# A change to a kernel

A Trainium2 kernel in raw Bass. Each change is traced through the code before it is run; then its result is given, and at the end why.

## The inputs

From the reference program:

~~~python
kernel_name = 'mk_gnn_preln_d2_gnn_r64_f4a013'
~~~

The reference program's inputs, by name, type and shape:

~~~text
x: float32 [100000, 48]
src: int32 [50000]
dst: int32 [50000]
edge_attr_40: float32 [50000, 40]
edge_weight: float32 [50000]
node_type_119: int32 [100000]
node_vec: float32 [100000]
L0_gnn_W1: float32 [48, 40]
L0_gnn_b1: float32 [48]
L0_gnn_W2: float32 [48, 48]
L0_gnn_b2: float32 [48]
L0_gnn_emb: float32 [119, 32]
L0_gnn_adaptW: float32 [32, 32]
L0_gnn_gamma: float32 [48]
L0_gnn_beta: float32 [48]
~~~

## The kernel

This version passes the check below. Parts that the changes do not touch are left out, as marked.

~~~python
from contextlib import ExitStack
import concourse.bass as bass
from concourse import mybir
F32 = mybir.dt.float32
I32 = mybir.dt.int32
BF16 = mybir.dt.bfloat16
ALU = mybir.AluOpType
ACT = mybir.ActivationFunctionType
AX = mybir.AxisListType.X
P = 128
N = 100000
H = 48
R = 40
NZ = 119
G = 32
J = 784
NP = P * J
NPACK = 3
JZ = 261
JN = JZ * NPACK
U = 7
C = 392
NB = C // U
E = C * P
GROUPS = (range(0, 4), range(4, 7))
MW = H + 2
JT = 28
NT = J // JT
CUTOFF = 6.0
EPS = 1e-5
PI = 3.141592653589793
ROUND = 12582912.0
assert NP >= N and P * JN >= N and NB % 2 == 0 and JT * NT == J and NT % 2 == 0
CSRC, CDST, ESRC, SPARE, BASE, CUT = range(6)
NF = 6
def in_pairs(eng, n, step, last_two=False):
    for r in range(3):
        step(0, r)
    pairs = (n - 1) // 2 - last_two
    with eng.Fori(1, pairs) as i:
        step(i, 1)
        step(i, 2)
    step(pairs, 1)
    if last_two:
        step(pairs, 2)
        step(pairs, 3)
SETUP = 38
CHAIN_X = 8
CHAIN_Y = 5
CHAIN_D = {"a": 6, "b": 4, "c": 5, 1: 2, 2: 2}
PAIRS = NT // 2
STORES = (3, 2, 1)
def landed(eng, i, r, s_sca):
    chunks = U * (r - 1)
    for q in range(2):
        eng.wait_ge(s_sca[q], (i * U + (chunks + 1 - q) // 2) * 16)
def half(i, r):
    return i + r // 2
def build(nc, xm, src_col, dst_col, w_col, src_row, dst_row, attrT, types, w1T, b1, w2T, b2, embT,
          adaptT, gamma, beta, out):
    ctx = ExitStack()
    with ctx:
        def sb(name, shape, dt=F32):
            return ctx.enter_context(nc.sbuf_tensor(name, shape, dt))
        def ps(name, shape, dt=F32):
            return ctx.enter_context(nc.psum_tensor(name, shape, dt))
        def sem(name):
            return ctx.enter_context(nc.semaphore(name))
        def dram(name, rows, width):
            return nc.dram_tensor(name, [rows, width], F32, kind="Internal").ap()
        sums = [[dram(f"sums{l}_{q}", NP + P, MW if l == 0 else H) for q in range(2)] for l in range(3)]
        gtab = [dram(f"gtab{l}", NP, H) for l in range(2)]
        x1tab = dram("x1tab", NP, H)
# ... lines 74 to 165 left out
        ones = sb("ones", [P, 2 * JT])
        assert 6 * C <= 2 * JT * H and 2 * U * P <= 2 * JT * H
        p_z = ps("p_z", [P, 2, 512])
        p_h = ps("p_h", [H, 512])
# ... lines 170 to 183 left out
        s_set = sem("s_set")
        s_nop = {e: sem(f"s_nop_{e}") for e in ("pool", "act", "dve", "pe", "sp")}
        s_row = [sem(f"s_row{q}") for q in range(2)]
        s_att = [sem(f"s_att{q}") for q in range(2)]
# ... lines 188 to 214 left out
        L = []
# ... lines 216 to 240 left out
        def hold(eng, name, s, v):
            eng.wait_ge(s, v)
            eng.nop().then_inc(s_nop[name], 1)
        def rows_of(table, n, t):
            w = n * table.shape[1]
            return table[0:NP, :].rearrange("(p j) f -> p (j f)", p=P)[:, bass.ds(t * w, w)]
        ZR = 56
        def zero_table(eng, table, done):
            view = table[0:NP, :].rearrange("(p j) f -> p (j f)", p=P)
            w = ZR * table.shape[1]
            for c in range(J // ZR):
                eng.dma_start(view[:, c * w:(c + 1) * w], zero[:, 0:w]).then_inc(done, 16)
            eng.dma_start(table[NP:NP + P, :], zero[:, 0:table.shape[1]]).then_inc(done, 16)
        ZD = 16 * (J // ZR + 1)
        ZS = J // (NB // 2)
        def zero_slice(eng, l, i):
            w = ZS * H
            eng.dma_start(sums[l][1][0:NP, :].rearrange("(p j) f -> p (j f)", p=P)[:, bass.ds(i * w, w)],
                          zero[:, 0:w]).then_inc(s_zeroed[l], 16)
        def pair_of(buf, w):
            return buf[:].rearrange("p q j f -> p (q j f)")[:, 0:2 * JT * w]
        @block.sync
        def _(sp):
            def dense_0():
                def load(i):
                    sp.dma_start(pair_of(dx, H + 1), rows_of(xm, 2 * JT, i)).then_inc(d_x[0][0], 16)
                    sp.dma_start(pair_of(da, MW), rows_of(sums[0][0], 2 * JT, i)).then_inc(d_a[0][0], 16)
                def store(i):
                    hold(sp, "sp", d_made[0], i + 1)
                    o = pair_of(do, H)
                    sp.dma_start(rows_of(gtab[0], 2 * JT, i), o).then_inc(d_out[0][0], 16)
                    sp.dma_start(rows_of(sums[1][0], 2 * JT, i), o).then_inc(d_out[0][0], 16)
                def store_x1(i):
                    hold(sp, "sp", d_y, i * 2 + 2)
                    sp.dma_start(rows_of(x1tab, 2 * JT, i), pair_of(dy, H)).then_inc(d_yout, 16)
                def turn(i):
                    hold(sp, "sp", d_used, i + 1)
                    hold(sp, "sp", d_deg, i * 2 + 2)
                    hold(sp, "sp", d_xb, i * 2 + 2)
                    hold(sp, "sp", d_st, i * 2 + 2)
                    load(i + 1)
                    if not isinstance(i, int):
                        store(i - 1)
                    store_x1(i)
# ... lines 285 to 293 left out
            def dense_12(l):
                def load(i, r):
                    q = r % 2
                    if l == 2:
                        sp.dma_start(pair_of((dh, dc)[q], H), rows_of(x1tab, 2 * JT, i * 2 + r)).then_inc(d_x[l][q], 16)
                    sp.dma_start(pair_of((da, dx)[q], H), rows_of(sums[l][0], 2 * JT, i * 2 + r)).then_inc(d_a[l][q], 16)
                def store(i, r):
                    q = r % 2
                    hold(sp, "sp", d_made[l], i * 2 + r + 1)
                    o = pair_of((do, dy)[q], H)
                    for table in ((gtab[1], sums[2][0]) if l == 1 else (out,)):
                        sp.dma_start(rows_of(table, 2 * JT, i * 2 + r), o).then_inc(d_out[l][q], 16)
                def turn(i, r):
                    store(i, r)
                    load(i, r + 2)
# ... lines 309 to 327 left out
            def load_batch(i, r):
                q = r % 2
                b = i * 2 + r
                cols = bass.ds(b * (U * P), U * P)
                sp.dma_start(srow[:, q, :], src_row[0:1, cols].to_broadcast([P, U * P])).then_inc(s_row[q], 16)
                sp.dma_start(drow[:, q, :], dst_row[0:1, cols].to_broadcast([P, U * P])).then_inc(s_row[q], 16)
            def load_att(i, r):
                q = r % 2
                sp.dma_start(att[:, q, :], attrT[:, bass.ds((i * 2 + r) * (U * P), U * P)]).then_inc(s_att[q], 16)
# ... lines 337 to 339 left out
            def prefetch(i, r):
                b = i * 2 + r
                hold(sp, "sp", s_same, b * U)
                load_batch(i, r + 1)
                hold(sp, "sp", s_hid, b * 2)
                load_att(i, r + 1)
            with sp.Fori(0, (NB - 2) // 2) as i:
                prefetch(i, 1)
                prefetch(i, 2)
                zero_slice(sp, 1, i)
            zero_slice(sp, 1, (NB - 2) // 2)
            for l in range(3):
                if l > 0:
                    t = L[l - 1]
                    def load_rows(i, r, t=t):
                        q = r % 2
                        cols = bass.ds((i * 2 + r) * (U * P), U * P)
                        sp.dma_start(srow[:, q, :], src_row[0:1, cols].to_broadcast([P, U * P])).then_inc(t["row"][q], 16)
                    if l == 1:
                        sp.wait_ge(s_same, NB * U)
                    else:
                        sp.wait_ge(L[0]["same"], NB)
                    load_rows(0, 0)
                    load_rows(0, 1)
                    with sp.Fori(0, (NB - 2) // 2) as i:
                        for r in (1, 2):
                            hold(sp, "sp", t["same"], i * 2 + r)
                            load_rows(i, r + 1)
                        if l == 1:
                            zero_slice(sp, 2, i)
                    if l == 1:
                        zero_slice(sp, 2, (NB - 2) // 2)
                sca = s_sca if l == 0 else L[l - 1]["sca"]
                for q in range(2):
                    sp.wait_ge(sca[q], 16 * C // 2)
                if l == 0:
                    dense_0()
                else:
                    dense_12(l)
        @block.gpsimd
        def _(pool):
            pool.iota(iota_f[:], [[1, JZ]], base=0, channel_multiplier=0,
                      allow_small_or_imprecise_dtypes=True).then_inc(s_iota, 1)
            pool.iota(iota_b[:], [[1, NZ]], base=0, channel_multiplier=0,
                      allow_small_or_imprecise_dtypes=True).then_inc(s_iota, 1)
            pool.iota(part[:], [[0, 1]], base=0, channel_multiplier=1,
                      allow_small_or_imprecise_dtypes=True).then_inc(s_iota, 1)
            pool.iota(ncentre[:], [[0, 1]], base=-(JN - 1) // 2, channel_multiplier=-JN,
                      allow_small_or_imprecise_dtypes=True).then_inc(s_iota, 1)
            pool.memset(upto[:], 1.0).then_inc(s_iota, 1)
            pool.memset(ident[:], 0.0).then_inc(s_iota, 1)
            pool.wait_ge(s_iota, 6)
            pool.affine_select(out=upto[:], in_=upto[:], compare_op=ALU.is_ge, fill=0.0, base=0,
                               pattern=[[-1, P]], channel_multiplier=1).then_inc(s_iota, 1)
            pool.affine_select(out=ident[:], in_=ident[:], compare_op=ALU.not_equal, fill=1.0, base=0,
                               pattern=[[-1, P]], channel_multiplier=1).then_inc(s_iota, 1)
            def edge_pass(table, width, dst_tables, s_gi, s_g, rows, s_si, s_sm, s_sc, rows_free, zeroed):
                def gather(q, k):
                    pool.indirect_dma_start(rows[:, q, k, :], None, table,
                                            bass.IndirectOffsetOnAxis(gidx[:, q, k:k + 1], 0)).then_inc(s_g[q], 16)
                def scatter(i, r, k):
                    c = U * r + k
                    q = c % 2
                    before_it = i * U + c // 2
                    if isinstance(before_it, int):
                        if before_it > 0:
                            pool.wait_ge(s_sc[q], 16 * before_it)
                    else:
                        hold(pool, "pool", s_sc[q], before_it * 16)
                    pool.indirect_dma_start(dst_tables[q], bass.IndirectOffsetOnAxis(scidx[:, r % 2, k:k + 1], 0),
                                            sm[:, r % 2, k, 0:width], None, compute_op=ALU.add).then_inc(s_sc[q], 16)
                def ready(i, r):
                    b = i * 2 + r
                    hold(pool, "pool", s_gi, b + 1)
                    s_free, per = rows_free
                    if isinstance(b, int):
                        if b >= 2:
                            hold(pool, "pool", s_free, (b - 1) * per)
                    else:
                        hold(pool, "pool", s_free, (b - 1) * per)
                def sums_ready(i, r):
                    b = i * 2 + r
                    hold(pool, "pool", s_sm, b + 1)
                    hold(pool, "pool", s_si, b + 1)
                def step(i, r):
                    ready(i, r)
                    for k in range(U):
                        gather(r % 2, k)
                        if k == 0:
                            sums_ready(i, r - 2)
                        scatter(i, r - 2, k)
                for r in range(2):
                    ready(0, r)
                    for k in range(U):
                        gather(r, k)
                for s, v in zeroed:
                    pool.wait_ge(s, v)
                step(0, 2)
                step(0, 3)
                with pool.Fori(1, (NB - 2) // 2) as i:
                    step(i, 2)
                    step(i, 3)
                for r in range(2):
                    sums_ready((NB - 2) // 2, r)
                    for k in range(U):
                        scatter((NB - 2) // 2, r, k)
            def accumulate(l):
                def step(i, r):
                    q = r % 2
                    hold(pool, "pool", d_a[l][q], (half(i, r) + 1) * 16)
                    for m in range(2):
                        pool.dma_start(pair_of((da, dx)[q], H)[:, m * JT * H:(m + 1) * JT * H],
                                       rows_of(sums[l][1], JT, i * 4 + (2 * r + m)),
                                       accum_op=ALU.add).then_inc(d_acc[l][q], 16)
                in_pairs(pool, PAIRS, step)
            def dense_0():
                def add_sums(i):
                    hold(pool, "pool", d_a[0][0], i * 16 + 16)
                    for m in range(2):
                        pool.dma_start(pair_of(da, MW)[:, m * JT * MW:(m + 1) * JT * MW],
                                       rows_of(sums[0][1], JT, i * 2 + m), accum_op=ALU.add).then_inc(d_acc[0][0], 16)
                def row_like(v):
                    return v.unsqueeze(1).to_broadcast([P, JT, H])
                def step(i, last=False):
                    for q in range(2):
                        pool.wait_ge(d_x[0][0], i * 16 + 16)
                        if not isinstance(i, int) or i > 0:
                            pool.wait_ge(d_y, i * 2)
                        pool.tensor_tensor(xb[:, q, :, :], dx[:, q, :, 0:H], row_like(bet[:]), ALU.add).then_inc(d_xb, 1)
                    for q in range(2):
                        pool.wait_ge(d_tot, i + 1)
                        if not isinstance(i, int) or i > 0:
                            pool.wait_ge(d_n, i * 2)
                        pool.tensor_tensor(st[:, q, :, :], da[:, q, :, 0:H],
                                           itot[:, q, :].unsqueeze(2).to_broadcast([P, JT, H]), ALU.mult).then_inc(d_st, 1)
                    for q in range(2):
                        pool.wait_ge(d_h, i * 2 + q + 1)
                        pool.wait_ge(d_st, i * 2 + q + 1)
                        pool.tensor_tensor(st[:, q, :, :], dh[:, q, :, :], st[:, q, :, :], ALU.add).then_inc(d_h2, 1)
                    if not last:
                        add_sums(i + 1)
                    for q in range(2):
                        pool.wait_ge(d_n, i * 2 + q + 1)
                        pool.tensor_tensor(dh[:, q, :, :], dh[:, q, :, :], row_like(gam[:]), ALU.mult).then_inc(d_gm, 1)
                    for q in range(2):
                        pool.wait_ge(d_gm, i * 2 + q + 1)
                        if not isinstance(i, int) or i > 0:
                            pool.wait_ge(d_yout, i * 16)
                            pool.wait_ge(d_made[0], i)
                        pool.tensor_tensor(dy[:, q, :, :], dh[:, q, :, :], xb[:, q, :, :], ALU.add).then_inc(d_y, 1)
                add_sums(0)
                step(0)
                with pool.Fori(1, PAIRS - 1) as i:
                    step(i)
                step(PAIRS - 1, last=True)
            edge_pass(xm, MW, sums[0], s_gidx, s_gat, xg, s_sidx, s_smc, s_sca, (s_msg, 1), [(s_zeroed[0], 2 * ZD)])
            for q in range(2):
                pool.wait_ge(s_sca[q], 16 * C // 2)
            dense_0()
            for l in (1, 2):
                t = L[l - 1]
                if l == 1:
                    pool.wait_ge(d_out[0][0], 32 * PAIRS)
                else:
                    for q in range(2):
                        pool.wait_ge(d_out[1][q], 16 * STORES[1] * PAIRS // 2)
                edge_pass(gtab[l - 1], H, sums[l], t["gidx"], t["gat"], gx, t["sidx"], t["smc"], t["sca"],
                          (t["sum"], 1), [(s_zeroed[l], 16 * (NB // 2) + 32)])
                for q in range(2):
                    pool.wait_ge(t["sca"][q], 16 * C // 2)
                accumulate(l)
        @block.scalar
        def _(act):
            act.dma_start(w1T_s[:], w1T).then_inc(s_const, 16)
            act.dma_start(b1_s[:], b1).then_inc(s_const, 16)
            act.dma_start(w2_s[0:H, :], w2T).then_inc(s_const, 16)
            act.dma_start(w2_s[H:H + 1, :], b2).then_inc(s_const, 16)
            act.dma_start(embT_s[:], embT).then_inc(s_const, 16)
            act.dma_start(adT_s[:], adaptT).then_inc(s_const, 16)
            act.dma_start(gam[:], gamma.to_broadcast([P, H])).then_inc(s_const, 16)
            act.dma_start(bet[:], beta.to_broadcast([P, H])).then_inc(s_const, 16)
            act.wait_ge(s_iota, 8)
            act.activation(identf[:], ident[:], ACT.Copy).then_inc(s_uc, 1)
            act.wait_ge(s_u, 1)
            act.activation(u_s[:], p_v[0:G, 0, 0:NZ], ACT.Copy).then_inc(s_uc, 1)
            act.wait_ge(s_u, 2)
            act.activation(tt_s[:], p_v[0:NZ, 1, 0:NZ], ACT.Copy).then_inc(s_uc, 1)
            act.wait_ge(s_arg, 1)
            act.activation(t1[:, 1, :], t1[:, 0, :], ACT.Sin, scale=PI / (2 * CUTOFF)).then_inc(s_sin, 1)
            def distances(i, r):
                q = r % 2
                b = i * 2 + r
                act.wait_ge(s_row[q], (half(i, r) + 1) * 32)
                if not isinstance(b, int) or b > 0:
                    act.wait_ge(s_mask, b * 2)
                for w, rows in enumerate((srow, drow)):
                    act.activation(dist[:, w, :], rows[:, q, :], ACT.Abs, bias=ncentre[:, 0:1]).then_inc(s_dist, 1)
            def hidden(i, r, m):
                b = i * 2 + r
                act.wait_ge(s_hid, b * 2 + m + 1)
                if m == 0 and (not isinstance(b, int) or b > 0):
                    act.wait_ge(s_gate, b)
                act.activation(hT[0:H, m * (U * P // 2):(m + 1) * (U * P // 2)], p_h[:, 0:U * P // 2],
                               ACT.Silu, bias=b1_s[:, 0:1]).then_inc(s_silu, 1)
            def messages(i, r):
                q = r % 2
                b = i * 2 + r
                first = isinstance(b, int) and b == 0
                act.wait_ge(s_tr, b + 1)
                if not first:
                    act.wait_ge(s_tv, b * 2)
                act.activation(ohT[:], p_t[:], ACT.Copy).then_inc(s_trc, 1)
                if not (isinstance(b, int) and b >= NB - 2):
                    distances(i, r + 2)
                act.wait_ge(s_nm, b + 1)
                for k in range(U):
                    last = act.activation(sq[:, k, :], xg[:, q, k, 0:H], ACT.Square, bias=nm[:, k:k + 1],
                                          accum_out=ss[:, k:k + 1])
                last.then_inc(s_ss, 1)
                act.wait_ge(s_ss, b * 2 + 1)
                act.activation(sd[:], ss[:], ACT.Sqrt, scale=1.0 / H, bias=epsc[:, 0:1]).then_inc(s_ss, 1)
                hidden(i, r, 0)
                act.wait_ge(s_nmr, b + 1)
                if not first:
                    act.wait_ge(s_msg, b)
                for k in range(U):
                    last = act.activation(hn[:, k, :], xg[:, q, k, 0:H], ACT.Relu, bias=nmr[:, k:k + 1],
                                          scale=rs[:, k:k + 1])
                last.then_inc(s_hn, 1)
                hidden(i, r, 1)
                copy_sums(i, r, s_sum, s_smc, s_sca, MW)
            def copy_sums(i, r, s_sum, s_smc, s_sca, w):
                b = i * 2 + r
                act.wait_ge(s_sum, b + 1)
                if not isinstance(b, int) or b >= 2:
                    landed(act, i, r, s_sca)
                act.activation(sm[:, r % 2, :, 0:w], p_s[:, :, 0:w], ACT.Copy).then_inc(s_smc, 1)
            act.wait_ge(s_iota, 8)
            act.wait_ge(s_const, 8 * 16)
            act.wait_ge(s_set, SETUP)
            distances(0, 0)
            distances(0, 1)
            in_pairs(act, NB, messages, last_two=True)
            def norm(m, i):
                for q in range(2):
                    act.wait_ge(d_req[m], i * 4 + q + 1)
                    act.activation(dq[:, q, :, :], dc[:, q, :, :], ACT.Square).then_inc(d_ans[m], 1)
                for q in range(2):
                    act.wait_ge(d_req[m], i * 4 + q + 3)
                    act.activation(rroot[:, q, :], rsq[:, q, :], ACT.Sqrt, scale=1.0 / H, bias=epsc[:, 0:1]).then_inc(d_ans[m], 1)
            def dense_step(i):
                norm("a", i)
                act.wait_ge(d_acc[0][0], i * 32 + 32)
                if not isinstance(i, int) or i > 0:
                    act.wait_ge(d_used, i)
                for q in range(2):
                    act.activation(rdeg[:, q, :], da[:, q, :, H + 1], ACT.Sqrt, bias=1.0).then_inc(d_deg, 1)
                if not isinstance(i, int) or i > 0:
                    norm("c", i - 1)
                norm("b", i)
            dense_step(0)
            with act.Fori(1, PAIRS) as i:
                dense_step(i)
            norm("c", PAIRS - 1)
            for l in (1, 2):
                t = L[l - 1]
                in_pairs(act, NB, lambda i, r: copy_sums(i, r, t["sum"], t["smc"], t["sca"], H))
        @block.tensor
        def _(pe):
            pe.wait_ge(s_const, 8 * 16)
            pe.matmul(p_v[0:G, 0, 0:NZ], adT_s[:], embT_s[:], start=True, stop=True).then_inc(s_u, 1)
            pe.wait_ge(s_uc, 2)
            pe.matmul(p_v[0:NZ, 1, 0:NZ], u_s[:], embT_s[:], start=True, stop=True).then_inc(s_u, 1)
            pe.wait_ge(s_uc, 3)
            pe.wait_ge(s_set, SETUP)
            def lookups(i, r, ks):
                b = i * 2 + r
                first = isinstance(b, int) and b == 0
                if 0 in ks:
                    pe.wait_ge(s_mask, b * 2 + 2)
                for k in ks:
                    for w in range(2):
                        if not (first and k == 0):
                            pe.wait_ge(s_zr, b * (2 * U) + 2 * k + w - 1)
                        for m in range(NPACK):
                            last = pe.matmul(p_z[:, w, 0:JZ], mask[:, r % 2, w, k * P:(k + 1) * P], ztab[:, m, :],
                                             start=(m == 0), stop=(m == NPACK - 1))
                        last.then_inc(s_zp, 1)
            def step(i, r, ahead=True):
                q = r % 2
                b = i * 2 + r
                first = isinstance(b, int) and b == 0
                def look(*ks):
                    if ahead:
                        lookups(i, r + 1, ks)
                hw = U * P // 2
                def hidden(m):
                    if not (first and m == 0):
                        hold(pe, "pe", s_silu, b * 2 + m)
                    pe.matmul(p_h[:, 0:hw], w1T_s[:], att[:, q, m * hw:(m + 1) * hw], start=True, stop=True).then_inc(s_hid, 1)
                look(0)
                pe.wait_ge(s_oh, b + 1)
                if not first:
                    pe.wait_ge(s_trc, b)
                for k in range(U):
                    last = pe.transpose(p_t[:, k * P:(k + 1) * P], oh[:, k, :], ident[:])
                last.then_inc(s_tr, 1)
                look(1)
                pe.wait_ge(s_trc, b + 1)
                for g, ks in enumerate(GROUPS):
                    if not first:
                        pe.wait_ge(s_ad, (b - 1) * U + ks[-1] + 1)
                    for k in ks:
                        for m in range(3):
                            last = pe.matmul(p_v[:, k, 0:NZ], ohT[:, k * P:(k + 1) * P], tt_b[:, m, :],
                                             start=(m == 0), stop=(m == 2))
                    last.then_inc(s_tv, 1)
                    look(2 + g)
                hold(pe, "pe", s_att[q], (half(i, r) + 1) * 16)
                hidden(0)
                look(4)
                look(5)
                hidden(1)
                look(6)
                pe.wait_ge(s_silu, b * 2 + 2)
                if not first:
                    pe.wait_ge(s_gru, b)
                for k in range(U):
                    last = pe.matmul(p_g[:, k, :], hT[:, k * P:(k + 1) * P], w2_s[:], start=True, stop=True)
                last.then_inc(s_gate, 1)
                sum_batch(i, r, msg, MW, s_msg, s_sum, s_smc)
            def sum_batch(i, r, rows, w, s_rows, s_sum, s_smc):
                b = i * 2 + r
                first = isinstance(b, int) and b == 0
                pe.wait_ge(s_rows, b + 1)
                if not first:
                    pe.wait_ge(s_smc, b)
                for k in range(U):
                    last = pe.matmul(p_s[:, k, 0:w], same[:, r % 2, k, :], rows[:, k, :], start=True, stop=True)
                last.then_inc(s_sum, 1)
            lookups(0, 0, range(U))
            in_pairs(pe, NB, lambda i, r: step(i, r, ahead=not (isinstance(i, int) and i * 2 + r == NB - 1)))
            for l in (1, 2):
                t = L[l - 1]
                def step(i, r):
                    q = r % 2
                    pe.wait_ge(t["gat"][q], (half(i, r) + 1) * (16 * U))
                    sum_batch(i, r, gx[:, q, :, :], H, t["same"], t["sum"], t["smc"])
                in_pairs(pe, NB, step)
        @block.vector
        def _(dve):
            dve.memset(zero[:], 0.0).then_inc(s_zero, 1)
            n = [0]
            def do_(ins):
                n[0] += 1
                ins.then_inc(s_set, 1)
                dve.wait_ge(s_set, n[0])
            do_(dve.memset(hT[:], 1.0))
            do_(dve.memset(msg[:], 1.0))
            do_(dve.memset(epsc[:], EPS))
            do_(dve.memset(ones[:], 1.0))
            dve.wait_ge(s_iota, 8)
            dve.wait_ge(s_cols, 64)
            dve.wait_ge(s_uc, 3)
            rest = tt_s[:]
            for m in range(3):
                do_(dve.tensor_copy(tt_b[:, m, :], rest))
                if m < 2:
                    do_(dve.tensor_tensor(tt_r[:, m, :], rest, tt_b[:, m, :], ALU.subtract))
                    rest = tt_r[:, m, :]
            do_(dve.tensor_scalar(t0[:, 0, :], wcol[:], 1.0 / (2 * CUTOFF), ROUND, ALU.mult, ALU.add))
            do_(dve.tensor_scalar(t0[:, 1, :], t0[:, 0, :], -ROUND, None, ALU.add))
            n[0] += 1
            dve.scalar_tensor_tensor(t1[:, 0, :], t0[:, 1, :], -2.0 * CUTOFF, wcol[:], ALU.mult, ALU.add).then_inc(s_arg, 1)
            n[0] -= 1
            for m in range(NPACK):
                do_(dve.tensor_scalar(ztab[:, m, :], ztab_i[:, m * JZ:(m + 1) * JZ], float(128 ** m), None, ALU.mult))
            do_(dve.tensor_copy(srcf[:], srci[:]))
            do_(dve.tensor_copy(ec[:, :, ESRC], srcf[:]))
            do_(dve.tensor_scalar(npp[:, 0:1], part[:], float(NP), None, ALU.add))
            do_(dve.tensor_scalar(ec[:, :, SPARE], srcf[:], -1.0, npp[:, 0:1], ALU.mult, ALU.add))
            do_(dve.tensor_tensor(ec[:, :, BASE], srcf[:], ec[:, :, SPARE], ALU.subtract))
            dve.wait_ge(s_sin, 1)
            do_(dve.tensor_tensor(t0[:, 0, :], t1[:, 1, :], t1[:, 1, :], ALU.mult))
            do_(dve.tensor_scalar(t0[:, 1, :], t0[:, 0, :], -1.0, 1.0, ALU.mult, ALU.add))
            do_(dve.scalar_tensor_tensor(ec[:, :, CUT], wcol[:], CUTOFF, t0[:, 1, :], ALU.is_lt, ALU.mult))
            for w, idx in enumerate((srci[:], dsti[:, 0:C])):
                do_(dve.tensor_scalar(t0[:, 0, :], idx, 0.5, 1.0 / JN, ALU.add, ALU.mult))
                do_(dve.tensor_scalar(t0[:, 1, :], t0[:, 0, :], -0.5, ROUND, ALU.add, ALU.add))
                do_(dve.tensor_scalar(t0[:, 0, :], t0[:, 1, :], -ROUND, None, ALU.add))
                do_(dve.scalar_tensor_tensor(t1[:, 0, :], t0[:, 0, :], -float(JN), idx, ALU.mult, ALU.add))
                do_(dve.tensor_scalar(t2[:, 0, :], t1[:, 0, :], float(JZ), None, ALU.is_ge))
                do_(dve.scalar_tensor_tensor(t2[:, 1, :], t1[:, 0, :], float(2 * JZ), t2[:, 0, :], ALU.is_ge, ALU.add))
                do_(dve.scalar_tensor_tensor(ec[:, :, CSRC + w], t2[:, 1, :], -float(JZ), t1[:, 0, :], ALU.mult, ALU.add))
                do_(dve.tensor_scalar(shi[:, :, w], t2[:, 1, :], 7.0, None, ALU.mult))
            for r in range(2):
                dve.tensor_copy(gidx[:, r, :], dsti[:, r * U:(r + 1) * U]).then_inc(s_gidx, 1)
            assert n[0] == SETUP, n[0]
            class Steps:
                def __init__(self, s, base):
                    self.s, self.base, self.n = s, base, 0
                def __call__(self, ins):
                    self.n += 1
                    ins.then_inc(self.s, 1)
                def done(self, k=None):
                    dve.wait_ge(self.s, self.base + (self.n if k is None else k))
            def masks(i, r, w):
                b = i * 2 + r
                dve.wait_ge(s_dist, b * 2 + w + 1)
                if not isinstance(b, int) or b >= 2:
                    dve.wait_ge(s_zp, (b - 1) * (2 * U))
                dve.tensor_scalar(mask[:, r % 2, w, :], dist[:, w, :], JN / 2, None, ALU.is_lt).then_inc(s_mask, 1)
            def step(i, r, types=True, messages=True):
                q = r % 2
                b = i * 2 + r
                first = isinstance(b, int) and b == 0
                c = b - 1
                q1 = (r - 1) % 2
                cx = Steps(s_chx, b * CHAIN_X)
                cy = Steps(s_chy, c * CHAIN_Y)
                cols = bass.ds(b * U, U)
                if types:
                    cx(dve.tensor_copy(bc[:], ec[:, cols, :]))
                    cx(dve.tensor_copy(bsh[:], shi[:, cols, :]))
                if messages:
                    hold(dve, "dve", s_gat[q1], (half(i, r - 1) + 1) * (16 * U))
                    cy(dve.reduce_sum(sx[:], xg[:, q1, :, 0:H], axis=AX))
                    cy.done()
                    dve.tensor_scalar(nm[:], sx[:], -1.0 / H, None, ALU.mult).then_inc(s_nm, 1)
                    if not (isinstance(b, int) and b == NB):
                        dve.tensor_copy(gidx[:, q1, :], dsti[:, bass.ds(b * U + U, U)]).then_inc(s_gidx, 1)
                def logit(k):
                    if k in (GROUPS[0][0], GROUPS[1][0]):
                        dve.wait_ge(s_tv, c * 2 + (1 if k == 0 else 2))
                    dve.scalar_tensor_tensor(junka[:, k, :], iota_f[:, 0:NZ], zfs[:, q1, k:k + 1], p_v[:, k, 0:NZ],
                                             ALU.is_equal, ALU.mult, accum_out=adap[:, k:k + 1]).then_inc(s_ad, 1)
                def factors():
                    dve.wait_ge(s_ss, c * 2 + 2)
                    cy(dve.reciprocal(rs[:], sd[:]))
                    cy(dve.tensor_tensor(cw[:], cut[:, q1, :], xg[:, q1, :, H], ALU.mult))
                    if not isinstance(b, int) or b >= 3:
                        landed(dve, i, r - 1, s_sca)
                        hold(dve, "dve", s_sidx, c)
                    dve.tensor_copy(scidx[:, q1, :], sidx[:, bass.ds(c * U, U)]).then_inc(s_sidx, 1)
                    cy.done(cy.n - 1)
                    dve.tensor_tensor(nmr[:], nm[:], rs[:], ALU.mult).then_inc(s_nmr, 1)
                if types:
                    dve.wait_ge(s_row[q], (half(i, r) + 1) * 32)
                    cx.done()
                    if not isinstance(b, int) or b >= 2:
                        dve.wait_ge(s_sum, b - 1)
                for k in range(U):
                    for w in range(2):
                        if types:
                            dve.wait_ge(s_zp, b * (2 * U) + 2 * k + w + 1)
                            dve.scalar_tensor_tensor(junk[:, w, :], iota_f[:], bc[:, k, w:w + 1], p_z[:, w, 0:JZ],
                                                     ALU.is_equal, ALU.mult, accum_out=zq[:, k, w:w + 1]).then_inc(s_zr, 1)
                        if messages and w == 0 and k >= 2:
                            logit(k - 2)
                        if types and w == 1:
                            dve.scalar_tensor_tensor(same[:, q, k, :], srow[:, q, k * P:(k + 1) * P],
                                                     bc[:, k, ESRC:ESRC + 1], upto[:], ALU.is_equal, ALU.mult,
                                                     accum_out=dup[:, k:k + 1]).then_inc(s_same, 1)
                    if messages and k == 4:
                        factors()
                    if types and k >= 5 and not (isinstance(b, int) and b == NB - 1):
                        masks(i, r + 1, k - 5)
                if messages:
                    logit(U - 2)
                if types:
                    dve.wait_ge(s_zr, (b + 1) * (2 * U))
                    cx(dve.tensor_copy(zi[:], zq[:]))
                    cx.done()
                if messages:
                    logit(U - 1)
                if types:
                    cx(dve.tensor_tensor(zi2[:], zi[:], bsh[:], ALU.logical_shift_right))
                    cx.done()
                if messages:
                    cy_ad = c * U + U
                    dve.wait_ge(s_ad, cy_ad)
                    dve.wait_ge(s_gate, c + 1)
                    dve.tensor_tensor(gg[:], p_g[:], adap[:].unsqueeze(2).to_broadcast([P, U, H]), ALU.add).then_inc(s_gru, 1)
                if types:
                    cx(dve.tensor_scalar(zi3[:], zi2[:], 127, None, ALU.bitwise_and))
                    cx.done()
                if messages:
                    dve.wait_ge(s_gru, c + 1)
                    cy(dve.tensor_tensor(gw[:], gg[:], cw[:].unsqueeze(2).to_broadcast([P, U, H]), ALU.mult))
                if types:
                    dve.tensor_copy(zfs[:, q, :], zi3[:, :, 0])
                    cx(dve.tensor_copy(zfd[:], zi3[:, :, 1]))
                if messages:
                    if not (isinstance(c, int) and c == 0):
                        dve.wait_ge(s_sum, c)
                    cy(dve.tensor_copy(msg[:, :, H], xg[:, q1, :, H]))
                    cy.done(cy.n - 1)
                    dve.wait_ge(s_hn, c + 1)
                    dve.tensor_tensor(msg[:, :, 0:H], hn[:], gw[:], ALU.mult).then_inc(s_msg, 1)
                    assert cy.n == CHAIN_Y, cy.n
                if types:
                    cx.done()
                    if not first:
                        dve.wait_ge(s_tr, b)
                    for k in range(U):
                        last = dve.tensor_scalar(oh[:, k, :], iota_b[:], zfd[:, k:k + 1], None, ALU.is_equal)
                    last.then_inc(s_oh, 1)
                    dve.tensor_copy(cut[:, q, :], bc[:, :, CUT])
                    dve.wait_ge(s_same, (b + 1) * U)
                    cx(dve.scalar_tensor_tensor(dupn[:], dup[:], 2.0, bc[:, :, SPARE], ALU.min, ALU.mult))
                    cx.done()
                    cx(dve.tensor_tensor(sidx[:, cols], dupn[:], bc[:, :, BASE], ALU.add))
                    cx.done()
                    assert cx.n == CHAIN_X, cx.n
            for w in range(2):
                masks(0, 0, w)
            step(0, 0, messages=False)
            for r in (1, 2):
                step(0, r)
            with dve.Fori(1, (NB - 1) // 2) as i:
                step(i, 1)
                step(i, 2)
            step((NB - 1) // 2, 1)
            step((NB - 1) // 2, 2, types=False)
            def wide(v):
                return v.unsqueeze(2).to_broadcast([P, JT, H])
            def deviation(m, i, rows, step):
                first = step.n
                for q in range(2):
                    step(dve.reduce_sum(rsum[:, q, :], rows(q), axis=AX))
                for q in range(2):
                    step.done(first + q + 1)
                    dve.scalar_tensor_tensor(dc[:, q, :, :], wide(rsum[:, q, :]), -1.0 / H, rows(q), ALU.mult,
                                             ALU.add).then_inc(d_req[m], 1)
                for q in range(2):
                    dve.wait_ge(d_ans[m], i * 4 + q + 1)
                    dve.reduce_sum(rsq[:, q, :], dq[:, q, :, :], axis=AX).then_inc(d_req[m], 1)
            def inverse(m, i, step):
                for q in range(2):
                    dve.wait_ge(d_ans[m], i * 4 + q + 3)
                    step(dve.reciprocal(rinv[m][:, q, :], rroot[:, q, :]))
            def stage_a(i):
                later = not isinstance(i, int) or i > 0
                step = Steps(d_ch["a"], i * CHAIN_D["a"])
                dve.wait_ge(d_x[0][0], i * 16 + 16)
                deviation("a", i, lambda q: dx[:, q, :, 0:H], step)
                dve.wait_ge(d_acc[0][0], i * 32 + 32)
                step(dve.tensor_scalar(rtot[:], da[:, :, :, H], 1e-8, None, ALU.max))
# ... lines 888 to 903 left out
            def stage_b(i):
                step = Steps(d_ch["b"], i * CHAIN_D["b"])
                dve.wait_ge(d_h2, i * 2 + 2)
                deviation("b", i, lambda q: st[:, q, :, :], step)
                inverse("b", i, step)
                for q in range(2):
                    step.done(step.n - 1 + q)
                    dve.tensor_tensor(dh[:, q, :, :], dc[:, q, :, :], wide(rinv["b"][:, q, :]), ALU.mult).then_inc(d_n, 1)
                assert step.n == CHAIN_D["b"], step.n
            def stage_c(i):
                step = Steps(d_ch["c"], i * CHAIN_D["c"])
                dve.wait_ge(d_y, i * 2 + 2)
                if not isinstance(i, int) or i > 0:
                    dve.wait_ge(d_out[0][0], i * 32)
                deviation("c", i, lambda q: dy[:, q, :, :], step)
                inverse("c", i, step)
                step.done()
# ... lines 921 to 935 left out
            def dense(l):
                def rows(buf):
                    return pair_of(buf, H).rearrange("p (j f) -> p j f", f=H)
                def wide2(v):
                    return v.unsqueeze(2).to_broadcast([P, 2 * JT, H])
                def pair(i, r):
# ... lines 942 to 953 left out
                    if l == 1:
                        step.done()
                        dve.tensor_tensor(rows((do, dy)[q]), rows((da, dx)[q]), wide2(fac2[:]), ALU.mult).then_inc(d_made[l], 1)
                    else:
                        step(dve.tensor_tensor(rows((dq, st)[q]), rows((da, dx)[q]), wide2(fac[:]), ALU.mult))
                        step.done()
                        dve.wait_ge(d_x[l][q], (half(i, r) + 1) * 16)
                        dve.tensor_tensor(rows((do, dy)[q]), rows((dq, st)[q]), rows((dh, dc)[q]), ALU.add).then_inc(d_made[l], 1)
                    assert step.n == CHAIN_D[l], step.n
                in_pairs(dve, PAIRS, pair)
            for l in (1, 2):
                t = L[l - 1]
                for r in range(2):
                    dve.tensor_copy(gidx[:, r, :], dsti[:, r * U:(r + 1) * U]).then_inc(t["gidx"], 1)
                def step(i, r):
                    q = r % 2
                    b = i * 2 + r
                    cols = bass.ds(b * U, U)
                    if not isinstance(b, int) or b > 0:
                        hold(dve, "dve", t["same"], b)
                    dve.tensor_copy(bc[:, :, 0], srcf[:, cols]).then_inc(t["stage"], 1)
                    dve.wait_ge(t["stage"], b + 1)
                    dve.wait_ge(t["row"][q], (half(i, r) + 1) * 16)
                    if not isinstance(b, int) or b >= 2:
                        dve.wait_ge(t["sum"], b - 1)
                    for k in range(U):
                        last = dve.tensor_scalar(same[:, q, k, :], srow[:, q, k * P:(k + 1) * P], bc[:, k, 0:1], None, ALU.is_equal)
                    last.then_inc(t["same"], 1)
                    if not isinstance(b, int) or b >= 2:
                        landed(dve, i, r, t["sca"])
                        hold(dve, "dve", t["sidx"], b)
                    dve.tensor_copy(scidx[:, q, :], sidx[:, cols]).then_inc(t["sidx"], 1)
                    if not (isinstance(b, int) and b == NB - 1):
                        hold(dve, "dve", t["gat"][q], (half(i, r) + 1) * (16 * U))
                        dve.tensor_copy(gidx[:, q, :], dsti[:, bass.ds(b * U + 2 * U, U)]).then_inc(t["gidx"], 1)
                in_pairs(dve, NB, step)
                dense(l)
def kernel(x, src, dst, edge_attr_40, edge_weight, node_type_119, node_vec, L0_gnn_W1, L0_gnn_b1, L0_gnn_W2,
# ... lines 992 to 995 left out
    def padded(a, n, fill=0):
        a = np.asarray(a)
        out = np.zeros((n,) + a.shape[1:], a.dtype)
        out[:a.shape[0]] = a
        if not isinstance(fill, int):
            out[a.shape[0]:] = fill
        return out
# ... lines 1003 to 1005 left out
    def by_chunk(a):
        return np.ascontiguousarray(a.reshape(C, P).T)
# ... lines 1008 to 1026 left out
    args = [nc.dram_tensor(k, a.shape, mybir.dt.from_np(a.dtype), kind="ExternalInput").ap() for k, a in arrays.items()]
    args.append(nc.dram_tensor("result", (NP, H), F32, kind="ExternalOutput").ap())
# ... lines 1029 to 1032 left out
~~~

## The check

Each version is built for the chip and then run in the instruction-level simulator with its race detector on. The run must end, and the outputs must be finite and agree with the reference within bounds. A version can fail by a data race, a semaphore race, a deadlock, NaN or inf, wrong values, a read of memory that it has not written, or a refusal by the build. The simulator fills memory that was never written with NaN and refuses most reads of bytes that still belong to an earlier tile.

## Change 1, to the kernel above

~~~diff
--- before.py
+++ after.py
@@ -559,6 +559,7 @@
                 act.wait_ge(s_ss, b * 2 + 1)
                 act.activation(sd[:], ss[:], ACT.Sqrt, scale=1.0 / H, bias=epsc[:, 0:1]).then_inc(s_ss, 1)
                 hidden(i, r, 0)
+                hidden(i, r, 1)
                 act.wait_ge(s_nmr, b + 1)
                 if not first:
                     act.wait_ge(s_msg, b)
@@ -566,7 +567,6 @@
                     last = act.activation(hn[:, k, :], xg[:, q, k, 0:H], ACT.Relu, bias=nmr[:, k:k + 1],
                                           scale=rs[:, k:k + 1])
                 last.then_inc(s_hn, 1)
-                hidden(i, r, 1)
                 copy_sums(i, r, s_sum, s_smc, s_sca, MW)
             def copy_sums(i, r, s_sum, s_smc, s_sca, w):
                 b = i * 2 + r
@@ -625,7 +625,7 @@
                             last = pe.matmul(p_z[:, w, 0:JZ], mask[:, r % 2, w, k * P:(k + 1) * P], ztab[:, m, :],
                                              start=(m == 0), stop=(m == NPACK - 1))
                         last.then_inc(s_zp, 1)
-            def step(i, r, ahead=True):
+            def step(i, r, ahead=True, further=True):
                 q = r % 2
                 b = i * 2 + r
                 first = isinstance(b, int) and b == 0
@@ -637,7 +637,6 @@
                     if not (first and m == 0):
                         hold(pe, "pe", s_silu, b * 2 + m)
                     pe.matmul(p_h[:, 0:hw], w1T_s[:], att[:, q, m * hw:(m + 1) * hw], start=True, stop=True).then_inc(s_hid, 1)
-                look(0)
                 pe.wait_ge(s_oh, b + 1)
                 if not first:
                     pe.wait_ge(s_trc, b)
@@ -658,15 +657,17 @@
                 hold(pe, "pe", s_att[q], (half(i, r) + 1) * 16)
                 hidden(0)
                 look(4)
+                hidden(1)
                 look(5)
-                hidden(1)
-                look(6)
                 pe.wait_ge(s_silu, b * 2 + 2)
                 if not first:
                     pe.wait_ge(s_gru, b)
                 for k in range(U):
                     last = pe.matmul(p_g[:, k, :], hT[:, k * P:(k + 1) * P], w2_s[:], start=True, stop=True)
                 last.then_inc(s_gate, 1)
+                look(6)
+                if further:
+                    lookups(i, r + 2, (0,))
                 sum_batch(i, r, msg, MW, s_msg, s_sum, s_smc)
             def sum_batch(i, r, rows, w, s_rows, s_sum, s_smc):
                 b = i * 2 + r
@@ -678,7 +679,12 @@
                     last = pe.matmul(p_s[:, k, 0:w], same[:, r % 2, k, :], rows[:, k, :], start=True, stop=True)
                 last.then_inc(s_sum, 1)
             lookups(0, 0, range(U))
-            in_pairs(pe, NB, lambda i, r: step(i, r, ahead=not (isinstance(i, int) and i * 2 + r == NB - 1)))
+            lookups(0, 1, (0,))
+            def step_or_last(i, r):
+                b = i * 2 + r
+                left = NB - 1 - b if isinstance(b, int) else 2
+                step(i, r, ahead=left >= 1, further=left >= 2)
+            in_pairs(pe, NB, step_or_last, last_two=True)
             for l in (1, 2):
                 t = L[l - 1]
                 def step(i, r):
~~~

### Trace

1. The hunks in order.
 - ACT `messages`: `hidden(i, r, 1)` moves from after the `hn` loop to directly after `hidden(i, r, 0)`. It touches `p_h`, `hT`, `s_hid`, `s_silu`.
 - PE `step` gains `further`.
 - `look(0)` at the top goes.
 - `hidden(1)` moves between `look(4)` and `look(5)`; `look(6)` moves after the `p_g` matmuls; `lookups(i, r + 2, (0,))` is added before `sum_batch`. These touch `p_z`, `mask`, `s_mask`, `s_zr`, `s_zp`, `s_hid`, `s_gate`.
 - The driver adds `lookups(0, 1, (0,))`, defines `step_or_last`, and uses `last_two=True`.

2. Coverage. NB=56, so `pairs` = 27-1 = 26. Steps are b=0,1,2; i=1..25 gives 3..52; then 53, 54, 55. The prologue does batch 0 whole and batch 1 k=0. Step 0 does batch 1 k=1..6, then batch 2 k=0. Step 30 does 31 k=1..6, then 32 k=0. Step 53 ends with 55 k=0; step 54 (left=1) does 55 k=1..6 only; step 55 does none. Each (batch, k) occurs once, in the old sequence, so `s_zp` keeps its meaning and ends at 784. For b=55, i=26, r=3: `half` is 27 and the wait is 28*16, matching 28 odd batches. `step_or_last` runs before `step` is redefined.

3. Does the early k=0 overwrite `p_z`? For batch b+2 the waits are `s_zr` >= 14(b+2)-1 for w=0 and 14(b+2) for w=1. With b=0 these are 27 and 28. Reads of batch 1 k=6 bring `s_zr` to 27 (w=0) and 28 (w=1). Each bank is free when written. The prologue waits 13 and 14 likewise.

4. Is `mask` ready and safe? The only mask wait sits under `if 0 in ks`: `s_mask` >= 2(b+2)+2, prologue 4. Later k read the same slot. DVE rewrites it for batch b+4 only after `s_zp` >= (b+3)*14, which covers all of batch b+2.

5. Can the new `s_mask` wait deadlock? Masks of b+2 are made in DVE step b+1 at k=5 and 6.
 - They need `s_zp` up to 14(b+2): `look(6)` was issued just before on PE.
 - `s_dist` for b+2 comes from ACT `messages(b)`, after `s_tr` b+1 and `s_tv` 2b; its rows need `s_same` 7(b+1), met in DVE step b, and SP's earlier `s_hid` >= 2b, met too.
 - The logits need `s_tv` 2b+2, already produced. `factors` needs `s_ss` 2b+2, which ACT issues before both silus.
 - `landed` needs scatters through b-2, fed by `copy_sums(b-2)`.
 - Neither `s_msg` b+1 nor `s_sum` b+1 is needed; the DVE start wait is `s_sum` >= b, given by PE step b-1.
 Prologue: `masks(0,1)` in DVE step 0 need only batch 0 lookups and `distances(0,1)`. No cycle.

6. Can ACT's earlier second silu block? It waits `s_hid` 2b+2. PE `hidden(1)` waits `s_silu` 2b+1 (first silu) and stands behind `look(4)`, which needs `s_zr` up to 14(b+1)+8, read by DVE at k=3. `factors` comes at k=4, so DVE needs no `s_nmr` consumer first. `look(5)` needs the k=4 reads, which precede `factors` in that iteration. PE then takes `s_silu` 2b+2 and `s_gru` b, both available. `look(6)` needs k=5 reads; their DVE predecessors are `factors` and its `s_ss`, met above.

7. After the loop DVE waits `s_gate` b+1, issued before `look(6)`, then `s_hn` b+1; ACT now does `hn` after both silus, with `s_nmr` from `factors`. `s_msg` b+1 follows, PE sums, ACT copies. For the last batch, DVE step 56 has `types=False`; no lookups are awaited.

8. Are buffers still protected? `hidden` waits `s_gate` b at m=0, and m=1 follows on the same queue, so old `hT` readers are done. `p_h` is rewritten only after `s_silu` 2b+1 or 2(b+1). `p_g` keeps `s_gru` b. `rs` and `nmr` are read by `hn` after `s_nmr` and rewritten after `s_hn`. `att` reload still waits `s_hid`.

9. Could `p_z` share a bank with another tensor? The declarations of `p_v`, `p_t`, `p_g`, `p_s` are left out. The accesses fit 2+1+2+1+1+1 = 8 banks, the number per partition the Trainium skill gives. Moved matmuls have the same shapes as before and each is a closed start/stop group.

10. `same` for batch b is held until DVE step b+2 passes `s_sum` >= b+1; the delayed `sum_batch(b)` depends on DVE step b+1 only, so neither race nor cycle follows.

11. The riskiest access is the batch b+2 k=0 lookup ahead of `sum_batch(b)`. It is closed by `pe.wait_ge(s_mask, b * 2 + 2)` and the `s_zr` wait, with masks produced before DVE asks for anything from that sum. The forecast is a pass.

Verdict before the run: it passes the check (chance of passing: 91 in 100).

### Result

The version passed the check.

## Why change 1 passed

A near version deadlocked:

~~~text
DeadlockException: Deadlock detected!
simulate(): machine quiescent with 10 timeline(s) still parked — deadlock:
  The program has branches, so an instruction said to be still to come may never run.
  Core 0: PE is stuck at I-5195 (FusedRegOps, just before kernel.py:625): s_mask (Sem123) is 112 and must be >= 114. Everything found on this core that adds to it has run; DVE I-4116 (TensorScalarPtr, kernel.py:757) is the last in program order.
[cut]
~~~

From that version to this one:

~~~diff
--- before.py
+++ after.py
@@ -685,5 +685,5 @@
                 left = NB - 1 - b if isinstance(b, int) else 2
                 step(i, r, ahead=left >= 1, further=left >= 2)
-            in_pairs(pe, NB, step_or_last)
+            in_pairs(pe, NB, step_or_last, last_two=True)
             for l in (1, 2):
                 t = L[l - 1]
~~~

The place most easily broken is the tail of the PE loop. Each step now runs `if further: lookups(i, r + 2, (0,))` just before `sum_batch`, and for k=0 `lookups` waits `pe.wait_ge(s_mask, b * 2 + 2)`. No batch 56 exists, so steps 54 and 55 must skip it. `step_or_last` can tell only when `b` is a Python int; inside `Fori` it sets `left` to 2.

With `last_two=True`, `pairs` is 55 // 2 - 1 = 26. The loop covers batches 3 to 52, and 53, 54 and 55 are issued with int indices, giving `left` = 2, 1 and 0. The last early lookup is for batch 55 and waits 2 * 55 + 2 = 112, exactly what the masks of 56 batches supply.

In the near version `pairs` is 27, so the loop reaches i=26, r=2, which is batch 54. There `further` stays true and the lookup for batch 56 waits 2 * 56 + 2 = 114. The message says so: `s_mask` "is 112 and must be >= 114", with everything found that adds to it already run. The only differing line is `in_pairs(pe, NB, step_or_last, last_two=True)`. The deciding rule comes from the code: a wait must not exceed the total of its increments. The message confirms it.

The trace in hindsight. The forecast was right. Step 2 decided it: it recounted `pairs` as 26, put batches 53, 54 and 55 outside the loop, and found that step 54 does "55 k=1..6 only". It did not say that `left` is fixed at 2 inside `Fori`, which is why that count matters.

Step 10 is false in "depends on DVE step b+1 only": `sum_batch` also has `pe.wait_ge(s_smc, b)`, met by ACT's copy of batch b-1. This does not change its conclusion.

Step 9 rested on left-out declarations; its bank total of 8 is inferred. The simulator pass settles the doubts about deadlock and races there, but not on the chip.

To carry over. When a loop body gains work for an item two ahead, check that the last two iterations are issued outside the hardware loop, where a Python test can drop that work, and compare the largest semaphore wait with the total of its increments.
